# A change to a kernel

A Trainium2 kernel in raw Bass. Each change is traced through the code before it is run; then its result is given, and at the end why.

## The inputs

From the reference program:

~~~python
kernel_name = 'mk_xattn_seq_d2_seqx_r8_a2e3fc'
~~~

The reference program's inputs, by name, type and shape:

~~~text
x: float32 [4, 256, 256]
ctx_2048: float32 [4, 64, 256]
mask_Bx1xSxS2_ff0: float32 [4, 1, 256, 64]
L0_xattn_Wq: float32 [256, 256]
L0_xattn_bq: float32 [256]
L0_xattn_Wk: float32 [256, 64]
L0_xattn_bk: float32 [64]
L0_xattn_Wv: float32 [256, 64]
L0_xattn_bv: float32 [64]
L0_xattn_Wo: float32 [256, 256]
L0_xattn_bo: float32 [256]
L0_xattn_gamma: float32 [256]
L0_xattn_beta: float32 [256]
L1_xattn_ln1_scale: float32 [256]
L1_xattn_ln1_offset: float32 [256]
L1_xattn_wq1: float32 [256, 2048]
L1_xattn_bq1: float32 [2048]
L1_xattn_wk1: float32 [256, 2048]
L1_xattn_bk1: float32 [2048]
L1_xattn_wv1: float32 [256, 2048]
L1_xattn_bv1: float32 [2048]
L1_xattn_wo1: float32 [2048, 256]
L1_xattn_bo1: float32 [256]
L1_xattn_bias_k1: float32 [1, 1, 16, 128]
L1_xattn_bias_v1: float32 [1, 1, 16, 128]
L1_xattn_ln2_scale: float32 [256]
L1_xattn_ln2_offset: float32 [256]
L1_xattn_wq2: float32 [256, 2048]
L1_xattn_bq2: float32 [2048]
L1_xattn_wk2: float32 [256, 2048]
L1_xattn_bk2: float32 [2048]
L1_xattn_wv2: float32 [256, 2048]
L1_xattn_bv2: float32 [2048]
L1_xattn_wo2: float32 [2048, 256]
L1_xattn_bo2: float32 [256]
L1_xattn_bias_k2: float32 [1, 1, 16, 128]
L1_xattn_bias_v2: float32 [1, 1, 16, 128]
L1_xattn_ln_mlp_scale: float32 [256]
L1_xattn_ln_mlp_offset: float32 [256]
L1_xattn_w_fc1: float32 [256, 1024]
L1_xattn_b_fc1: float32 [1024]
L1_xattn_w_fc2: float32 [1024, 256]
L1_xattn_b_fc2: float32 [256]
~~~

## The kernel

This version passes the check below. Parts that the changes do not touch are left out, as marked.

~~~python
from contextlib import ExitStack
from functools import partial
import concourse.bass as bass
from concourse import mybir
F32, F32R = mybir.dt.float32, mybir.dt.float32r
ALU = mybir.AluOpType
ACT = mybir.ActivationFunctionType
AX_X = mybir.AxisListType.X
P = 128
B, S, S2, D = 4, 256, 64, 256
DC = D // P
TILES = B * S // P
# ... lines 13 to 20 left out
LAYERS, H, K = 2, 16, 128
HP = H // 2
KEYS = S2 + 1
CK = B * S2
SLOTS = 4
F = 1024
FC = F // P
# ... lines 28 to 31 left out
W_MAT = W_BV
# ... lines 33 to 37 left out
SPLIT_FROM = H + SLOTS
SCALE0, SCALE1 = HD ** -0.5, K ** -0.5
N_FILLS = 8
WARM_UPS = 12
def some(n):
    return not (isinstance(n, int) and n <= 0)
def kv_of(t):
    return t[:, 0:W_MAT].rearrange("p (a c) -> p a c", a=2)[:, :, 0:D]
# ... lines 46 to 51 left out
def build(nc, x_tok, xT_d, ctxT_d, mask_d, w0_d, cols0_d, rows_d, heads_d, bo_d, ln_d, fc1_d, bfc1_d, fc2_d,
          blockmask_d, ident_d, out_d):
    with ExitStack() as ctx:
# ... lines 55 to 58 left out
        def over(name, shape, where, skip=0, dtype=F32R):
            return nc.alloc_sbuf_tensor_at(name, shape, dtype, offset=place[where] + 4 * skip)
        def pb(name, shape):
            return ctx.enter_context(nc.psum_tensor(name, shape, F32))
        def sem(name):
            return ctx.enter_context(nc.semaphore(name))
# ... lines 65 to 68 left out
        X = sb("X", [P, TILES, D])
        ctxT = sb("ctxT", [P, DC, CK])
# ... lines 71 to 79 left out
        mask = sb("mask", [P, TILES, S2])
# ... lines 81 to 87 left out
        kT0 = sb("kT0", [P, DC, CK])
        kblk = sb("kblk", [P, DC, HT, S2])
        vblk = sb("vblk", [P, B, KVH, CT])
        qT0 = sb("qT0", [P, DC, S])
        scores_sb = sb("scores_sb", [P, 2, NH * S2])
# ... lines 93 to 101 left out
        ring = [sb(f"ring{w}", [P, W_MAT]) for w in range(SLOTS)]
        hcols = sb("hcols", [P, LAYERS * H, HEAD_COLS])
        kv_cols = sb("kv_cols", [P, 2, LAYERS * H])
        bq_now = sb("bq_now", [P, SLOTS])
        kT = sb("kT", [P, SLOTS, CK])
        vT = sb("vT", [P, SLOTS, CK])
        AC = sb("AC", [P, DC + 1, B, H, S2])
        VW = sb("VW", [P, B, HP, D])
# ... lines 110 to 112 left out
        xn = [sb(f"xn{i}", [P, D]) for i in range(2)] + [over("xn2", [P, D], "oT0", 0, F32), over("xn3", [P, D], "y0", 0, F32)]
        hT = [over(f"hT{i}", [P, DC, P], "qT0", i * DC * P, F32) for i in range(2)]
        sx = sb("sx", [P, H, KEYS])
        pxm = sb("pxm", [P, 2, H * KEYS])
        vo0 = over("vo0", [P, 4, P], "pxm", H * KEYS + HP * S2, F32)
        vblk_now = over("vblk_now", [P, KVH, CT], "pxm", HP * KEYS, F32)
        px = pxm[:, 0, :].rearrange("p (h t) -> p h t", t=KEYS)
        pm = pxm[:, 1, 0:H * S2].rearrange("p (h t) -> p h t", t=S2)
        mx = sb("mx", [P, H])
        sm = sb("sm", [P, H])
        rs = sb("rs", [P, H])
        pT = pT0[:, 0:HP, :]
        fc1 = sb("fc1", [P, DC, F])
        first_xn = xn[0:2] + [over(f"first_xn{j}", [P, D], "fc1", j * D, F32) for j in range(2)]
        bfc1 = sb("bfc1", [P, FC])
        fc2 = over("fc2", [P, FC, D], "kT0", 0, F32)
        fc1h, fc1l = over("fc1h", [P, DC, F], "scores_sb"), over("fc1l", [P, DC, F], "fc1")
# ... lines 130 to 135 stand in the diff
        GELUS = 4
        gelu = over("gelu", [P, GELUS, HALF * P], "AC", FC * HALF * P, F32)
        s_banks = pb("s_banks", [P, 4, 512])
        bank4 = pb("bank4", [P, 512])
        bank5 = pb("bank5", [P, 512])
        bank6 = pb("bank6", [P, 512])
        bank7 = pb("bank7", [P, 512])
        s0_ps = s_banks[:, 0:RT, :]
        pT0_ps = bank4[:, :]
# ... lines 145 to 161 left out
        def kT_ps(layer, w):
            return kT_bank[layer][:, w % 2 * CK:w % 2 * CK + CK]
        def vT_ps(layer, w):
            return vT_bank[layer][:, w % 2 * CK:w % 2 * CK + CK]
        def ac_ps(layer, w):
            return ac_bank[layer][w % 2].rearrange("p (c t) -> p c t", c=DC)
        def vw_ps(layer, w):
            return vw_bank[layer][w % 2].rearrange("p (b d) -> p b d", b=2)
        def bqk_ps(layer, w):
            return bqk_bank[layer][:, w % 2 * CK:w % 2 * CK + CK]
# ... lines 172 to 178 left out
        ident_in, bv_in, ln_in = (sem(n) for n in ("ident_in", "bv_in", "ln_in"))
        ctx_in, w0_in, w0v_in, x_in, xt0_in, xt_in, mask_in, const_in, rows_in, mlp_in = (
            sem(n) for n in ("ctx_in", "w0_in", "w0v_in", "x_in", "xt0_in", "xt_in", "mask_in", "const_in", "rows_in", "mlp_in"))
        out_done = sem("out_done")
        fills = sem("fills")
        wkrep_done = sem("wkrep_done")
        ln_stats, ln_mv, ln_eps, ln_rstd, ln_done = (
            sem(n) for n in ("ln_stats", "ln_mv", "ln_eps", "ln_rstd", "ln_done"))
        bqs_done, kT0_mm, kT0_out, v0_mm, v0_out, q0_mm, q0_out, kblk_done = (
            sem(n) for n in ("bqs_done", "kT0_mm", "kT0_out", "v0_mm", "v0_out", "q0_mm", "q0_out", "kblk_done"))
        s0_mm, sc0_done, mx0_done, sub0_done, exp0_done = (
            sem(n) for n in ("s0_mm", "sc0_done", "mx0_done", "sub0_done", "exp0_done"))
        vblk_now_done, vo0_out, pT0_mm, pT0_out, pv0_mm, o0_mm, rden0_done, o0_done, oT0_mm, oT0_out, wo0_mm, y0_done = (
            sem(n) for n in ("vblk_now_done", "vo0_out", "pT0_mm", "pT0_out", "pv0_mm", "o0_mm", "rden0_done", "o0_done", "oT0_mm", "oT0_out",
                             "wo0_mm", "y0_done"))
        xbo_done, z1_done, x1_done = (sem(n) for n in ("xbo_done", "z1_done", "x1_done"))
        w_in = [sem(f"w_in{w}") for w in range(SLOTS)]
        bo_in, hcols0_in, hcols1_in, hcols2_in = (sem(n) for n in ("bo_in", "hcols0_in", "hcols1_in", "hcols2_in"))
        head_of_row_done = sem("head_of_row_done")
        kv_cols_done = sem("kv_cols_done")
# ... lines 199 to 201 left out
        kT_mm, kT_out, vT_mm, vT_out, ac_mm, ac_out, bqk_mm, bqk_out = (
            sem(n) for n in ("kT_mm", "kT_out", "vT_mm", "vT_out", "ac_mm", "ac_out", "bqk_mm", "bqk_out"))
        headcols = sem("headcols")
        vw_mm, vw_even_out, vw_odd_out = (sem(n) for n in ("vw_mm", "vw_even_out", "vw_odd_out"))
        bias_added, out_bias_mm, out_bias_done, xbias_done = (
            sem(n) for n in ("bias_added", "out_bias_mm", "out_bias_done", "xbias_done"))
        hT_mm, hT_out, s_mm, sx_done, mx_done, sub_done, exp_done, sm_done, rs_done, pm_done = (
            sem(n) for n in ("hT_mm", "hT_out", "s_mm", "sx_done", "mx_done", "sub_done", "exp_done", "sm_done",
                             "rs_done", "pm_done"))
        half_mm, half_sx, half_mx, half_sub, half_exp, half_sm, half_rs, half_pm = (
            sem(n) for n in ("half_mm", "half_sx", "half_mx", "half_sub", "half_exp", "half_sm", "half_rs", "half_pm"))
        pT_mm, pT_out, o_mm, x_done = (sem(n) for n in ("pT_mm", "pT_out", "o_mm", "x_done"))
        hTm_mm, hTm_out, g_mm, g_out, y_mm, y_done = (
            sem(n) for n in ("hTm_mm", "hTm_out", "g_mm", "g_out", "y_mm", "y_done"))
# ... lines 216 to 221 stand in the diff
        def fc_quarter(q):
            if q < DC:
                return fc1l[:, q], fc1[:, q], fc1h[:, q]
            at = slice((q - DC) * FC // 2, (q - DC + 1) * FC // 2)
            return fc2l[:, at], fc2[:, at], fc2h[:, at]
        block = ctx.enter_context(nc.Block())
        ROUNDS = LAYERS * H // SLOTS
        HEADS0 = H
        @block.sync
        def _(sp):
            sp.dma_start(ctxT[:], ctxT_d).then_inc(ctx_in, 16)
            sp.dma_start(w0[:, :, 0:D + KVH * HD], w0_d[:, :, 0:D + KVH * HD]).then_inc(w0_in, 16)
            sp.dma_start(ring[0][:], heads_d[0, :, 0:W_MAT]).then_inc(w_in[0], 16)
# ... lines 235 to 238 left out
            sp.dma_start(ring[1][:], heads_d[1, :, 0:W_MAT]).then_inc(w_in[1], 16)
            for w in range(2, SLOTS):
                sp.dma_start(ring[w][:], heads_d[w, :, 0:W_MAT]).then_inc(w_in[w], 16)
# ... lines 242 to 252 left out
            with sp.Fori(1, H // SLOTS + 1) as r:
                for w in range(SLOTS):
                    sp.wait_ge(vw_mm, SLOTS * (r - 1) + w + 1)
                    sp.wait_ge(bias_added, SLOTS * (r - 1) + w + 1)
                    sp.dma_start(ring[w][:], heads_d[bass.ds(SLOTS * r + w, 1), :, 0:W_MAT].rearrange('a p c -> p (a c)'))\
                        .then_inc(w_in[w], 16)
            sp.wait_ge(hT_mm, HALF)
            sp.dma_start(fc1[:], fc1_d).then_inc(mlp_in, 16)
# ... lines 261 to 263 left out
            def keys_values(h):
                w = h % SLOTS
                if h < SPLIT_FROM + SLOTS:
                    sp.wait_ge(vT_mm, h - SLOTS + 1)
                else:
                    sp.wait_ge(w_lo, h - SLOTS - SPLIT_FROM + 1)
                sp.dma_start(kv_of(ring[w]), kv_of(heads_d[h, :, 0:W_MAT])).then_inc(kv_in[w], 16)
            def query_out(h):
                w = h % SLOTS
                sp.wait_ge(vw_mm, h - SLOTS + 1)
                sp.wait_ge(bias_added, h - SLOTS + 1)
                sp.dma_start(qo_of(ring[w]), qo_of(heads_d[h, :, 0:W_MAT])).then_inc(w_in[w], 16)
# ... lines 276 to 286 left out
        def _(pool):
# ... lines 288 to 292 left out
            pool.memset(sx[:, :, S2:KEYS], 0.0).then_inc(fills, 1)
            pool.wait_ge(fills, 6)
            pool.memset(vblk[0:S2, :, :, 2 * HD:2 * HD + 1], 1.0).then_inc(fills, 1)
            pool.wait_ge(fills, 7)
            pool.memset(vblk[S2:P, :, :, 2 * HD + 1:2 * HD + 2], 1.0).then_inc(fills, 1)
            pool.wait_ge(fills, N_FILLS)
            def key_blocks(b):
                pool.wait_ge(s0_mm, 2 * b)
                for c in range(DC):
                    pool.tensor_tensor(
                        kblk[:, c], kT0[:, c, bass.ds(b * S2, S2)].unsqueeze(1).to_broadcast([P, HT, S2]),
                        head_of_row[:, :].unsqueeze(2).to_broadcast([P, HT, S2]), ALU.mult).then_inc(kblk_done, 1)
            def values_of(b):
                if some(b):
# ... lines 307 to 323 left out
            def x_plus_bo(i):
                at = X[:, bass.ds(i, 1), :].rearrange("p a d -> p (a d)")
                pool.tensor_tensor(at, at, rows[:, 0:D], ALU.add).then_inc(xbo_done, 1)
# ... lines 327 to 359 left out
            def x_plus_bias(n, layer):
                pool.wait_ge(ln_done, ln_of1(n) + 1)
                at = X[:, bass.ds(n - layer * TILES, 1), :].rearrange("p a d -> p (a d)")
                pool.tensor_tensor(at, at, bo_rows[:, layer, :], ALU.add).then_inc(xbias_done, 1)
            def columns_of(first, n, layer):
                at = slice(first, first + n)
                diagonal = first * (HEAD_COLS + 1) - layer * H
                bias_v = hcols_flat[:, diagonal:diagonal + (n - 1) * (HEAD_COLS + 1) + 1:HEAD_COLS + 1]
                def column(j):
                    return hcols[:, at, j:j + 1].rearrange("p h c -> p (h c)")
                pool.tensor_tensor(kv_cols[:, C_K, at], column(C_BK), column(C_BIAS_K), ALU.subtract)                    .then_inc(kv_cols_done, 1)
                pool.tensor_tensor(kv_cols[:, C_V, at], column(C_BV), bias_v, ALU.subtract).then_inc(kv_cols_done, 1)
# ... lines 372 to 398 left out
            with pool.Fori(SLOTS + 1, LAYERS * SLOTS) as r:
# ... lines 400 to 409 left out
            def hTm_low(i):
                pool.wait_ge(hTm_hi, i + 1)
                at = slice(i * P, (i + 1) * P)
                pool.tensor_tensor(hTml[:, :, at], hTm[i % 2], hTmh[:, :, at].bitcast(F32), ALU.subtract)\
# ... lines 414 to 427 left out
        def _(act):
# ... lines 429 to 435 left out
            for c in range(DC):
                act.wait_ge(kT0_mm, c + 1)
                nc.scalar.activation(kT0[:, c], s_banks[:, c, 0:CK], ACT.Identity,
                                     bias=cols0[:, DC + c:DC + c + 1]).then_inc(kT0_out, 1)
            def q_out(b):
                if some(b):
# ... lines 442 to 446 left out
            def exp0(i, p, c):
                act.wait_ge(sub0_done, DC * i + c + 1)
                x = sc0[p][:, c * RT * HT * S2:(c + 1) * RT * HT * S2]
                nc.scalar.activation(x, x, ACT.Exp).then_inc(exp0_done, 1)
            def pT0_copy(i, g):
                act.wait_ge(pT0_mm, 4 * i + g + 1)
                if g == 0 and some(i):
                    act.wait_ge(pv0_mm, i)
                nc.scalar.copy(pT0[:, 4 * g:4 * g + 4], pT0_ps.rearrange("p (j t) -> p j t", j=4))\
                    .then_inc(pT0_out, 1)
            def vo0_copy(i):
                act.wait_ge(pv0_mm, i + 1)
                nc.scalar.copy(vo0[:], vo0_ps.rearrange("p (j t) -> p j t", j=4)).then_inc(vo0_out, 1)
            def oT0_copy(i, ps=oT0_ps):
                act.wait_ge(oT0_mm, i + 1)
                nc.scalar.copy(oT0[:], ps.rearrange("p (c t) -> p c t", c=DC)).then_inc(oT0_out, 1)
            def kT_copies(h, w, layer=0):
                act.wait_ge(kT_mm, h + 2)
                for j in range(2):
                    nc.scalar.activation(kT[:, w + j], kT_ps(layer, w + j), ACT.Identity,
                                         bias=kv_cols[:, C_K, bass.ds(h + j, 1)]).then_inc(kT_out, 1)
            def vT_copies(h, w, layer=0):
                act.wait_ge(vT_mm, h + 2)
                for j in range(2):
                    nc.scalar.activation(vT[:, w + j], vT_ps(layer, w + j), ACT.Identity,
                                         bias=kv_cols[:, C_V, bass.ds(h + j, 1)]).then_inc(vT_out, 1)
            def ac_copy(h, hh, w, layer=0):
                act.wait_ge(ac_mm, h + 1)
                nc.scalar.copy(AC[:, 0:DC, :, hh, :].rearrange("p c b a t -> p c b (a t)"),
                               ac_ps(layer, w).rearrange("p c (b t) -> p c b t", b=B)).then_inc(ac_out, 1)
            def bqk_copy(k, hh, layer=0):
                act.wait_ge(bqk_mm, k + 1)
                nc.scalar.copy(AC[:, DC, :, hh, :], bqk_bank[layer].rearrange("p (h b t) -> p b h t", h=2, b=B))\
# ... lines 480 to 482 left out
                nc.scalar.activation(px[:, 0:HP], px[:, 0:HP], ACT.Exp, scale=SCALE1).then_inc(half_exp, 1)
            def vw_odd(h, hp, w, layer=0):
                act.wait_ge(vw_mm, h + 1)
                rows_to = slice(S2 * (w % 2), S2 * (w % 2) + S2)
                nc.scalar.copy(VW[rows_to, 1::2, hp, :].rearrange("p b a d -> p b (a d)"), vw_ps(layer, w)[S2:P])\
                    .then_inc(vw_odd_out, 1)
            def hT_out_of(ps, n, p, layer):
                at = 4 * layer
                for c in range(DC):
# ... lines 492 to 497 stand in the diff
                h1, h2 = SLOTS * b + w1, SLOTS * b + w2
                hp = bass.ds(i, 1)
                next_tile = not (last and p == 1)
                kT_copies(h1, w1)
                pT0_copy(i, 0)
                vT_copies(h1, w1)
                oT0_copy(i - 1)
# ... lines 505 to 510 stand in the diff
                    for n in range(2):
# ... lines 512 to 517 stand in the diff
                pT0_copy(i, 3)
                if next_tile:
                    ac_copy(h2, bass.ds(h2, 1), w2)
                    vw_odd(h2, hp, w2)
                else:
                    first_exp(0)
                if p == 0 and not last:
                    q_out(b + 1)
                vo0_copy(i)
                bqk_copy(i, bass.ds(h1, 2))
                if next_tile:
                    exp0(i + 1, 1 - p, 0)
                else:
                    vw_odd(h1, hp, w1, 2)
                    vw_odd(h2, hp, w2, 2)
            act.wait_ge(bqs_done, 1)
            for c in range(DC):
# ... lines 535 to 538 left out
            kT_copies(0, 0, 2)
            exp0(0, 0, 0)
            vT_copies(0, 0, 2)
            ac_copy(0, bass.ds(0, 1), 0)
            pT0_copy(0, 0)
            vw_odd(0, bass.ds(0, 1), 0)
            pT0_copy(0, 1)
            exp0(0, 0, 1)
            pT0_copy(0, 2)
# ... lines 548 to 553 stand in the diff
            exp0(1, 1, 0)
            act.wait_ge(kv_cols_done, 4)
            tile0(0, 1)
            with act.Fori(1, B - 1) as b:
                tile0(b, 0)
                tile0(b, 1)
            tile0(B - 1, 0, last=True)
            tile0(B - 1, 1, last=True)
            def hT_copies(n, p, layer):
# ... lines 563 to 568 left out
            def pT_copy(n, g):
                act.wait_ge(pT_mm, 2 * n + g + 1)
                if g == 0 and some(n):
                    act.wait_ge(o_mm, n)
                nc.scalar.copy(pT[:, 4 * g:4 * g + 4], pT_ps[g][:, :].rearrange("p (j t) -> p j t", j=4))\
                    .then_inc(pT_out, 1)
            def hTm_copies(i):
                act.wait_ge(hTm_mm, i + 2)
                at = 4 * LAYERS
                for t in range(i, i + 2):
                    if t >= 2:
                        act.wait_ge(hTm_lo, t - 1)
                    for c in range(DC):
                        nc.scalar.activation(hTm[t % 2][:, c], hTm_ps[t][:, c * P:(c + 1) * P],
                                             ACT.Identity, bias=ln_all[:, at + DC + c:at + DC + c + 1],
                                             scale=ln_all[:, at + c:at + c + 1]).then_inc(hTm_out, 1)
                    act.wait_ge(hTm_out, DC * (t + 1))
                    nc.scalar.copy(hTmh[:, :, t * P:(t + 1) * P], hTm[t % 2]).then_inc(hTm_hi, 1)
            def fc_high(q):
                act.wait_ge(mlp_in, 48)
                low, w, high = fc_quarter(q)
                nc.scalar.copy(high, w).then_inc(fc_hi, 1)
# ... lines 591 to 621 left out
            def pair1(k, at, w, last=False, high=None):
                h, hp = 2 * k, bass.ds(at, 1)
                after = (w + 2) % SLOTS
                ac_copy(h, bass.ds(2 * at, 1), w, 1)
                if not last:
                    vw_odd(h, hp, w, 1)
                    kT_copies(h + 2, after, 1)
                if high:
                    high(h + SLOTS, w)
                ac_copy(h + 1, bass.ds(2 * at + 1, 1), w + 1, 1)
                if not last:
                    vw_odd(h + 1, hp, w + 1, 1)
                    vT_copies(h + 2, after, 1)
                if high:
                    high(h + SLOTS + 1, w + 1)
                bqk_copy(k, bass.ds(2 * at, 2), 1)
                if last:
                    for j in range(2):
                        vw_odd(h + j, hp, w + j, 1)
            def high(h, w):
                act.wait_ge(kv_in[w], 4 * (h - w) - 4 * SPLIT_FROM + 16)
                act.wait_ge(vT_mm, h - SLOTS + 1)
                nc.scalar.copy(wh[:, w // 2, w % 2], kv_of(ring[w])).then_inc(w_hi, 1)
            vT_copies(H, 0, 1)
            act.wait_ge(o_mm, TILES)
            nc.scalar.copy(ctxTh[:], ctxT[:]).then_inc(ctx_hi, 1)
            fc_high(3)
            with act.Fori(SLOTS, LAYERS * SLOTS - 1) as r:
# ... lines 650 to 666 left out
        def _(dve):
# ... lines 668 to 677 left out
            for c in range(DC):
                dve.wait_ge(kT0_out, c + 1)
                nc.vector.tensor_tensor(
                    kblk[:, c], kT0[:, c, 0:S2].unsqueeze(1).to_broadcast([P, HT, S2]),
                    head_of_row[:, :].unsqueeze(2).to_broadcast([P, HT, S2]), ALU.mult).then_inc(kblk_done, 1)
            def tile_of(i):
                return X[:, bass.ds(i, 1), :].rearrange("p a d -> p (a d)")
            def ln_moments(x, n):
                if some(n):
# ... lines 687 to 691 left out
            def ln_normal(out, x, n):
                dve.wait_ge(ln_rstd, n + 1)
                nc.vector.tensor_scalar(out, x, mv[:, 0:1], rstd[:], ALU.subtract, ALU.mult).then_inc(ln_done, 1)
# ... lines 695 to 706 left out
            def batch_normal(k):
                first, n = BATCHES[k]
                dve.wait_ge(m_rstd, k + 1)
                for j in range(n):
# ... lines 711 to 714 left out
                    nc.vector.tensor_scalar((first_xn if k == 0 else xn)[j][:], tile_of(first + j), mv4[:, j, 0:1], rstd4[:, j:j + 1],
                                            ALU.subtract, ALU.mult).then_inc(m_done, 1)
            dve.wait_ge(mask_in, 16)
            def half0(p, c):
                return sc0[p][:, c * RT * HT * S2:(c + 1) * RT * HT * S2].rearrange("p (h t) -> p h t", t=S2)
            def max_of0(c):
                return mx0[:, c * RT * HT:(c + 1) * RT * HT]
            def masked0(i, p, c):
# ... lines 723 to 725 left out
                nc.vector.tensor_tensor(
                    half0(p, c).rearrange("p (r g) t -> p r g t", r=RT),
                    s0_ps[:, :, c * HT * S2:(c + 1) * HT * S2].rearrange("p r (g t) -> p r g t", t=S2),
                    mask[:, bass.ds(i, 1), :].unsqueeze(1).to_broadcast([P, RT, HT, S2]), ALU.add)\
                    .then_inc(sc0_done, 1)
            def max0(i, p, c):
                dve.wait_ge(sc0_done, DC * i + c + 1)
                nc.vector.tensor_reduce(max_of0(c), half0(p, c), AX_X, ALU.max).then_inc(mx0_done, 1)
            def sub0(i, p, c):
                dve.wait_ge(mx0_done, DC * i + c + 1)
                nc.vector.tensor_tensor(half0(p, c), half0(p, c), max_of0(c).unsqueeze(2)
                                        .to_broadcast([P, RT * HT, S2]), ALU.subtract).then_inc(sub0_done, 1)
# ... lines 738 to 748 left out
            def residual0(i, ps=wo0_ps):
                dve.wait_ge(wo0_mm, i + 1)
                if some(i):
# ... lines 752 to 757 left out
            def normal0(i):
                if some(i):
                    dve.wait_ge(z1_done, i)
                ln_normal(z0[:], y0[:], i)
            def bias_v_add(h, w, layer):
                dve.wait_ge(w_in[w], (h - w) * 4 + 16)
                column = bias_v_at(h, layer)
                if isinstance(h, int) and h % H == 0:
                    if layer:
                        dve.wait_ge(out_bias_mm, layer)
                    nc.vector.tensor_scalar(bias_acc[:], ring[w][:, W_O:], column, None, ALU.mult)                        .then_inc(bias_added, 1)
                else:
                    dve.wait_ge(bias_added, h)
                    nc.vector.scalar_tensor_tensor(bias_acc[:], ring[w][:, W_O:], column, bias_acc[:],
# ... lines 772 to 777 left out
            def vw_even(h, hp, w, layer=0):
                dve.wait_ge(vw_mm, h + 1)
                rows_to = slice(S2 * (w % 2), S2 * (w % 2) + S2)
                nc.vector.tensor_copy(VW[rows_to, 0::2, hp, :].rearrange("p b a d -> p b (a d)"),
                                      vw_ps(layer, w)[0:S2]).then_inc(vw_even_out, 1)
            def divide(h, done):
                nc.vector.tensor_tensor(pm[:, h, :], px[:, h, 0:S2], rs[:, h].unsqueeze(2)
                                        .to_broadcast([P, HP, S2]), ALU.mult).then_inc(done, 1)
            def add_bqk(h, layer, half, done):
                nc.vector.tensor_tensor(sx[:, h, 0:S2], first_sx_ps[layer][half].rearrange("p (j t) -> p j t", t=S2),
# ... lines 788 to 790 left out
            def subtract(h, done):
                nc.vector.tensor_tensor(px[:, h, :], sx[:, h, :], mx[:, h].unsqueeze(2).to_broadcast([P, HP, KEYS]),
                                        ALU.subtract).then_inc(done, 1)
            def total(h, done):
                nc.vector.tensor_reduce(sm[:, h], px[:, h, :], AX_X, ALU.add).then_inc(done, 1)
            def first_half(layer):
                h0 = slice(0, HP)
# ... lines 798 to 802 left out
                dve.wait_ge(half_mx, layer + 1)
                subtract(h0, half_sub)
            def first_half_weights(layer):
                h0 = slice(0, HP)
                dve.wait_ge(half_exp, layer + 1)
                total(h0, half_sm)
                dve.wait_ge(half_sm, layer + 1)
                nc.vector.reciprocal(rs[:, h0], sm[:, h0]).then_inc(half_rs, 1)
                if layer:
# ... lines 812 to 817 stand in the diff
                h1, h2 = SLOTS * b + w1, SLOTS * b + w2
                hp = bass.ds(i, 1)
                next_tile = not (last and p == 1)
                max0(i, p, 1)
                out0(i - 1, 1 - p)
                sub0(i, p, 1)
                if next_tile:
                    bias_v_add(h1, w1, 0)
                    bias_v_add(h2, w2, 0)
# ... lines 827 to 836 stand in the diff
                        dve.wait_ge(x1_done, HALF)
                        batch_moments(0)
                else:
                    batch_normal(0)
                    residual0(i - 1)
                    moments0(i - 1)
                    normal0(i - 1)
                    first_half(0)
                    bias_v_add(h1, w1, 0)
                    bias_v_add(h2, w2, 0)
                    first_half_weights(0)
            dve.wait_ge(fills, N_FILLS)
            v_ps = v0_ps.rearrange("p (b k d) -> p b k d", b=B, k=KVH)
            bv = rows[:, 4 * D:].rearrange("p (k d) -> p k d", k=KVH).unsqueeze(1).to_broadcast([P, B, KVH, HD])
            for c in range(DC):
# ... lines 852 to 855 left out
            vw_even(0, bass.ds(0, 1), 0)
            dve.wait_ge(bv_in, 16)
            dve.wait_ge(v0_mm, 1)
            for half in range(2):
                part = slice(S2 * half, S2 * half + S2)
                nc.vector.tensor_tensor(vblk[part, :, :, HD * half:HD * half + HD], v_ps[part], bv[part], ALU.add)\
                    .then_inc(v0_out, 1)
            for c in range(DC):
                masked0(1, 1, c)
                bias_v_add(c, c, 0)
# ... lines 866 to 871 stand in the diff
                tile0(b, 0)
                tile0(b, 1)
            tile0(B - 1, 0, last=True)
            tile0(B - 1, 1, last=True)
            def scores_out(n, b):
                dve.wait_ge(s_mm, n + 1)
                nc.vector.tensor_tensor(
                    sx[:, :, 0:S2], sx_ps.rearrange("p r (j t) -> p (r j) t", t=S2),
                    AC[:, DC, bass.ds(b, 1)].rearrange("p a h t -> p (a h) t"), ALU.add).then_inc(sx_done, 1)
# ... lines 881 to 883 left out
                nc.vector.tensor_tensor(px[:], sx[:], mx[:].unsqueeze(2).to_broadcast([P, H, KEYS]), ALU.subtract)\
# ... lines 885 to 890 left out
            def weights(n):
                dve.wait_ge(rs_done, n + 1)
                if some(n):
                    dve.wait_ge(pT_mm, 2 * n)
                nc.vector.tensor_tensor(pm[:], px[:, :, 0:S2], rs[:].unsqueeze(2).to_broadcast([P, H, S2]),
                                        ALU.mult).then_inc(pm_done, 1)
            def first_tile(layer):
                n = layer * TILES
                h1 = slice(HP, H)
                w = SLOTS - 2
# ... lines 901 to 903 left out
                add_bqk(h1, layer, 1, sx_done)
                dve.wait_ge(sx_done, n + 1)
                maximum(h1, mx_done)
                dve.wait_ge(mx_done, n + 1)
                subtract(h1, sub_done)
                for j in range(2):
                    vw_even(heads + j, bass.ds(HP - 1, 1), w + j, 1 if layer else 2)
# ... lines 911 to 913 left out
                total(h1, sm_done)
                dve.wait_ge(sm_done, n + 1)
                nc.vector.reciprocal(rs[:, h1], sm[:, h1]).then_inc(rs_done, 1)
                dve.wait_ge(rs_done, n + 1)
                divide(h1, pm_done)
# ... lines 919 to 922 left out
            def attention(layer):
                n0 = layer * TILES
                heads = layer * H + H
                def pair(b, first=False, last=False):
                    for p in range(2):
# ... lines 928 to 949 left out
                        if last and p == 1 and not mlp:
                            dve.wait_ge(rs_done, n + 1)
                            dve.wait_ge(pT_mm, 2 * n)
                            divide(slice(0, HP), half_pm)
                            divide(slice(HP, H), pm_done)
# ... lines 955 to 969 left out
            def low(h, w):
                dve.wait_ge(w_hi, h - SPLIT_FROM + 1)
                nc.vector.tensor_tensor(wl[:, w // 2, w % 2], kv_of(ring[w]), wh[:, w // 2, w % 2].bitcast(F32),
                                        ALU.subtract).then_inc(w_lo, 1)
            def pair1(k, at, w, split=True):
                h, hp = 2 * k, bass.ds(at, 1)
                for j in range(2):
                    bias_v_add(h + j, w + j, 1)
                    vw_even(h + j, hp, w + j, 1)
                    if split:
                        low(h + SLOTS + j, w + j)
            dve.wait_ge(hcols2_in, 16)
            dve.wait_ge(ctx_hi, 1)
            nc.vector.tensor_tensor(ctxTl[:], ctxT[:], ctxTh[:].bitcast(F32), ALU.subtract).then_inc(ctx_lo, 1)
            def fc_low(q):
                dve.wait_ge(fc_hi, q + 1)
                low, w, high = fc_quarter(q)
                nc.vector.tensor_tensor(low, w, high.bitcast(F32), ALU.subtract).then_inc(fc_lo, 1)
# ... lines 988 to 1001 left out
            with dve.Fori(SLOTS + 1, LAYERS * SLOTS - 1) as r:
# ... lines 1003 to 1006 left out
            for j in range(2):
                bias_v_add(LAYERS * H - 2 + j, SLOTS - 2 + j, 1)
            first_half_weights(1)
            attention(1)
            def gelu_parts(k):
# ... lines 1012 to 1017 left out
                nc.vector.tensor_tensor(gTl[:, f], gelu[:, k % GELUS], gTh[:, f].bitcast(F32), ALU.subtract)\
# ... lines 1019 to 1039 left out
        def _(pe):
            def mm(out, lhsT, rhs, k=0, n=1, **kw):
                return nc.tensor.matmul(out, lhsT, rhs, start=(k == 0), stop=(k == n - 1), **kw)
            def mm3(out, lhsT, rhs, k=0, n=1, **kw):
                (ah, al), (bh, bl) = lhsT, rhs
                nc.tensor.matmul(out, ah, bh, start=(k == 0), stop=False, **kw)
                nc.tensor.matmul(out, al, bh, start=False, stop=False, **kw)
                return nc.tensor.matmul(out, ah, bl, start=False, stop=(k == n - 1), **kw)
# ... lines 1048 to 1053 left out
            for m in range(DC):
                for c in range(DC):
                    last = mm(s_banks[:, m, 0:CK], wk_rep[:, c, m * P:(m + 1) * P], ctxT[:, c], c, DC)
                last.then_inc(kT0_mm, 1)
            def q0(b, i=None):
# ... lines 1059 to 1062 left out
                else:
                    pe.wait_ge(xt_in, 16)
                    if some(i):
                        pe.wait_ge(y0_done, i)
                for m in range(DC):
                    for c in range(DC):
                        last = mm(ps[m], w0[:, c, m * P:(m + 1) * P], xT[:, c, bass.ds(b * S, S)], c, DC,
                                  skip_group_check=True)
                    last.then_inc(q0_mm, 1)
            q0(0)
            def s0(i, p):
# ... lines 1074 to 1076 left out
                if some(i):
                    pe.wait_ge(sc0_done, DC * i)
                    pe.wait_ge(kT_out, 2 * i)
                    pe.wait_ge(vT_out, 2 * i)
                else:
                    pe.wait_ge(kT0_out, DC)
                for c in range(DC):
                    for t in range(RT):
                        rows_of = slice(t * ROWS, (t + 1) * ROWS)
                        last = mm(s0_ps[:, t, c * HT * S2:(c + 1) * HT * S2], qT0[rows_of, c, p * P:(p + 1) * P],
                                  kblk[rows_of, c].rearrange("p g t -> p (g t)"), skip_group_check=True)
                last.then_inc(s0_mm, 1)
            def turn0(i, p, g):
                if g % 2 == 0:
                    pe.wait_ge(exp0_done, DC * i + g // 2 + 1)
                if some(4 * i + g):
                    pe.wait_ge(pT0_out, 4 * i + g)
                if g == 0 and some(i):
# ... lines 1095 to 1099 left out
            def values0(i, b):
                pe.wait_ge(pT0_out, 4 * i + 4)
                pe.wait_ge(vblk_now_done, b + 1)
                for hp in range(NH // 2):
                    j, at = hp % 4, hp // 4
                    last = mm(vo0_ps[j * CT:(j + 1) * CT, at * P:(at + 1) * P], vblk_now[:, hp * 2 // G, :], pT0[:, hp],
                              skip_group_check=True)
                last.then_inc(pv0_mm, 1)
            def turn_back0(i):
                pe.wait_ge(vo0_out, i + 1)
                if some(i):
# ... lines 1111 to 1119 left out
            def wo0(i, ps=wo0_ps):
                pe.wait_ge(oT0_out, i + 1)
                for c in range(DC):
                    last = mm(ps, oT0[:, c], w0[:, c, D + 2 * KVH * HD:], c, DC, skip_group_check=True)
                last.then_inc(wo0_mm, 1)
            def keys(h, w, layer=0):
                pe.wait_ge(w_in[w], (h - w) * 4 + 16)
                if some(h):
                    pe.wait_ge(kT_out, h - w % 2)
                if layer == 0:
                    pe.wait_ge(sc0_done, h - w % 2 + DC)
                for c in range(DC):
                    last = mm(kT_ps(layer, w), ring[w][:, W_K + c * K:W_K + (c + 1) * K], ctxT[:, c], c, DC,
                              skip_group_check=True)
                last.then_inc(kT_mm, 1)
            def vals(h, w, layer=0):
                if some(h):
                    pe.wait_ge(vT_out, h - w % 2)
                for c in range(DC):
# ... lines 1139 to 1144 stand in the diff
                for c in range(DC):
                    at = slice(c * K, (c + 1) * K)
                    last = mm3(kT_ps(1, w), (wh[:, w // 2, w % 2, 0, at], wl[:, w // 2, w % 2, 0, at]),
                               (ctxTh[:, c], ctxTl[:, c]), c, DC, skip_group_check=True)
                last.then_inc(kT_mm, 1)
            def vals3(h, w):
                pe.wait_ge(vT_out, h - w % 2)
                for c in range(DC):
                    at = slice(c * K, (c + 1) * K)
                    last = mm3(vT_ps(1, w), (wh[:, w // 2, w % 2, 1, at], wl[:, w // 2, w % 2, 1, at]),
                               (ctxTh[:, c], ctxTl[:, c]), c, DC, skip_group_check=True)
                last.then_inc(vT_mm, 1)
            def ac(h, w, layer=0):
                pe.wait_ge(kT_out, h + 1)
                if layer == 1:
                    pe.wait_ge(w_in[w], (h - w) * 4 + 16)
                if layer == 1:
                    pe.wait_ge(ac_out, h - 1)
                elif some(h):
                    pe.wait_ge(ac_out, h)
                for j in range(DC):
                    last = mm(ac_ps(layer, w)[:, j], ring[w][:, W_QT + j * P:W_QT + (j + 1) * P], kT[:, w],
                              skip_group_check=True)
                last.then_inc(ac_mm, 1)
            def bqk(k, h, w, layer=0):
                pe.wait_ge(headcols, k + 1)
                if some(k):
# ... lines 1172 to 1174 left out
                for j in range(2):
                    last = mm(bqk_ps(layer, w + j), bq_now[:, w + j:w + j + 1].to_broadcast([P, P]), kT[:, w + j], skip_group_check=True)
                last.then_inc(bqk_mm, 1)
            def vw(h, w, layer=0):
                pe.wait_ge(vT_out, h + 1)
                if layer == 1:
                    pe.wait_ge(vw_even_out, h - 1)
# ... lines 1182 to 1184 left out
                elif some(h):
                    pe.wait_ge(vw_even_out, h)
                    pe.wait_ge(vw_odd_out, h)
                for pair_of in range(2):
                    at = slice(pair_of * P, (pair_of + 1) * P)
                    last = mm(vw_ps(layer, w)[:, pair_of], vT[:, w, at], ring[w][:, W_O:], skip_group_check=True)
                last.then_inc(vw_mm, 1)
# ... lines 1192 to 1200 left out
            def first_scores(layer, half):
# ... lines 1202 to 1204 left out
                if layer == 0:
                    pe.wait_ge(sc0_done, DC * TILES)
                elif half == 0:
                    pe.wait_ge(x_done, n)
                else:
                    pe.wait_ge(vT_out, LAYERS * H)
                for c in range(DC):
                    last = mm(first_sx_ps[layer][half], hT[0][:, c],
                              AC[:, c, 0, half * HP:(half + 1) * HP, :].rearrange("p h t -> p (h t)"), c, DC)
                last.then_inc(s_mm if half else half_mm, 1)
            def tile0(b, p, last=False):
                i = 2 * b + p
# ... lines 1217 to 1230 stand in the diff
                ac(h1, w1)
                if next_tile:
                    s0(i + 1, 1 - p)
                    wo0(i - 1)
                else:
                    wo0(i - 1)
                    pe.wait_ge(vT_out, H)
                    for n in range(2):
                        hT_turn(first_hT_ps[n], n, n)
                turn0(i, p, 2)
                if next_tile:
                    vw(h1, w1)
                ac(h2, w2)
                if not next_tile:
                    first_scores(0, 0)
                turn0(i, p, 3)
                if next_tile:
                    vw(h2, w2)
# ... lines 1249 to 1251 left out
                if not next_tile:
                    pe.wait_ge(hT_out, 2 * DC)
                bqk(i, h1, w1)
            def context_values():
                wv = slice(D + KVH * HD, D + 2 * KVH * HD)
                pe.wait_ge(w0v_in, 16)
                for b in range(B):
                    for half in range(2):
                        for c in range(DC):
                            last = mm(v0_ps[S2 * half:S2 * half + S2, b * KVH * HD:(b + 1) * KVH * HD],
                                      ctxT[:, c, b * S2:(b + 1) * S2], w0[:, c, wv], c, DC)
                last.then_inc(v0_mm, 1)
            s0(0, 0)
            keys(0, 0, 2)
            keys(1, 1, 2)
            vals(0, 0, 2)
            vals(1, 1, 2)
            ac(0, 0)
            pe.wait_ge(ident_in, 16)
            pe.wait_ge(kT_out, 2)
            turn0(0, 0, 0)
            context_values()
            pe.wait_ge(vT_out, 2)
            vw(0, 0)
            turn0(0, 0, 1)
            s0(1, 1)
            turn0(0, 0, 2)
            ac(1, 1)
            turn0(0, 0, 3)
            vw(1, 1)
            pe.wait_ge(v0_out, 2)
# ... lines 1283 to 1288 stand in the diff
                tile0(b, 1)
            tile0(B - 1, 0, last=True)
            tile0(B - 1, 1, last=True)
            def hT_turn_ahead(n, p):
                pe.wait_ge(hT_out, DC * n)
                hT_turn(hT_ps, n, p)
            def scores(n, p, b):
                pe.wait_ge(hT_out, DC * n + DC)
                if some(n):
                    pe.wait_ge(sx_done, n)
# ... lines 1299 to 1304 left out
            def half_turn(n, g):
                if some(n):
                    pe.wait_ge(pT_out, 2 * n)
                for j in range(4):
                    hp = 4 * g + j
                    last = nc.tensor.transpose(pT_ps[g][:, j * P:(j + 1) * P],
                                               pm[:, 2 * hp:2 * hp + 2, :].rearrange("p h t -> p (h t)"), ident[:])
# ... lines 1312 to 1328 left out
            def values(n, b, halfway=None):
                if some(n):
                    pe.wait_ge(x_done, n)
                for hp in range(HP):
                    if halfway and hp == HP // 2:
                        halfway()
                    if hp % 4 == 0:
                        pe.wait_ge(pT_out, 2 * n + hp // 4 + 1)
                    last = mm(o_ps, pT[:, hp], VW[:, bass.ds(b, 1), hp, :].rearrange("p a d -> p (a d)"), hp, HP)
# ... lines 1338 to 1349 left out
            def fc1_product(half, f):
# ... lines 1351 to 1355 left out
                for c in range(DC):
                    w, t = slice(f * P, (f + 1) * P), slice(half * HALF * P, (half + 1) * HALF * P)
                    last = mm3(g_ps[f % 2], (fc1h[:, c, w], fc1l[:, c, w]), (hTmh[:, c, t], hTml[:, c, t]), c, DC)
                last.then_inc(g_mm, 1)
            def attention(layer):
                n0 = layer * TILES
                heads = layer * H + H
                def pair(b, first=False, last=False):
                    n = n0 + 2 * b
                    mlp = last and layer + 1 == LAYERS
                    for p in range(2):
                        if p == 0:
# ... lines 1368 to 1372 left out
                            if first:
                                if layer == 0:
                                    turn_o0(TILES - 1, 1, last_oT0_ps)
                                pe.wait_ge(vw_even_out, heads)
# ... lines 1377 to 1379 left out
                        elif not mlp:
                            for w in range(2):
                                vals(heads + w, w, layer + 1)
# ... lines 1383 to 1394 left out
                        if last and p == 0 and not mlp:
                            for w in range(2):
                                keys(heads + w, w, layer + 1)
# ... lines 1398 to 1408 left out
                for j in range(2):
                    vw(heads - 2 + j, SLOTS - 2 + j, 1 if layer else 2)
# ... lines 1411 to 1418 left out
            def pair1(k, w, ahead=False, last=False, split=True):
                h, after = 2 * k, (w + 2) % SLOTS
                keys_of, vals_of = (keys3, vals3) if split else (partial(keys, layer=1), partial(vals, layer=1))
# ... lines 1422 to 1442 left out
            with pe.Fori(SLOTS, LAYERS * SLOTS - 2) as r:
# ... lines 1444 to 1449 left out
            for half in range(TILES // HALF):
# ... lines 1451 to 1456 left out
                for j, f in order:
# ... lines 1458 to 1462 left out
                    t = slice(j * P, (j + 1) * P)
                    last = mm3(y_ps[i % len(y_ps)], (gTh[:, f, t], gTl[:, f, t]), (fc2h[:, f], fc2l[:, f]), f, FC)
                    if f == FC - 1:
                        last.then_inc(y_mm, 1)
def kernel(**inputs):
# ... lines 1468 to 1479 left out
    for i in range(LAYERS):
        def get(name):
            return a[f"{p1}{name}{i + 1}"]
        for at, name in ((W_K, "wk"), (W_V, "wv")):
            heads[i, :, :, at:at + D] = get(name).reshape(DC, P, H, K).transpose(2, 1, 0, 3).reshape(H, P, D)
        heads[i, :, :, W_QT:W_QT + D] = get("wq").reshape(D, H, K).transpose(1, 2, 0)
        heads[i, :, :, W_O:W_O + D] = get("wo").reshape(H, K, D)
        for h in range(H):
            heads[i, h, :, W_BV + h] = get("bias_v").reshape(H, K)[h]
        for j, name in enumerate(("bk", "bq", "bias_k", "bv")):
            heads[i, :, :, W_COL + j] = get(name).reshape(H, K)
# ... lines 1491 to 1493 left out
    arrays = {
        "x_tok": x.reshape(TILES, P, D).transpose(1, 0, 2),
        "xT": rows_by_chunk(x.reshape(-1, D).T),
        "ctxT": rows_by_chunk(c.reshape(-1, D).T),
        "mask": a["mask_Bx1xSxS2_ff0"].reshape(TILES, P, S2).transpose(1, 0, 2),
# ... lines 1499 to 1505 left out
        "fc1": rows_by_chunk(a[p1 + "w_fc1"]),
# ... lines 1507 to 1522 left out
~~~

## The check

Each version is built for the chip and then run in the instruction-level simulator with its race detector on. The run must end, and the outputs must be finite and agree with the reference within bounds. A version can fail by a data race, a semaphore race, a deadlock, NaN or inf, wrong values, a read of memory that it has not written, or a refusal by the build. The simulator fills memory that was never written with NaN and refuses most reads of bytes that still belong to an earlier tile.

## Change 1, to the kernel above

~~~diff
--- before.py
+++ after.py
@@ -130,6 +130,8 @@
         fc2h, fc2l = over("fc2h", [P, FC, D], "scores_sb", DC * F), over("fc2l", [P, FC, D], "kT0")
         wh, wl = (over(n, [P, SLOTS // 2, 2, 2, D], where) for n, where in (("wh", "xT"), ("wl", "mask")))
         ctxTh, ctxTl = over("ctxTh", [P, DC, CK], "z0"), over("ctxTl", [P, DC, CK], "o0_0")
+        w0h, w0l = (over(n, [P, 2, 2, D], "fc1", i * F) for i, n in enumerate(("w0h", "w0l")))
+        ctx0h, ctx0l = (over(n, [P, DC, CK], "pxm", i * H * KEYS) for i, n in enumerate(("ctx0h", "ctx0l")))
         hTm = [z[:].rearrange("p (c t) -> p c t", c=DC) for z in (z0, z1)]
         hTmh, hTml = over("hTmh", [P, DC, B * S], "xT"), over("hTml", [P, DC, B * S], "mask")
         gTh, gTl = over("gTh", [P, FC, HALF * P], "ring0"), over("gTl", [P, FC, HALF * P], "AC")
@@ -216,6 +218,7 @@
         xb2_done = sem("xb2_done")
         kv_in = [sem(f"kv_in{w}") for w in range(SLOTS)]
         ctx_hi, ctx_lo, w_hi, w_lo = (sem(n) for n in ("ctx_hi", "ctx_lo", "w_hi", "w_lo"))
+        ctx0_hi, ctx0_lo, w0_hi, w0_lo = (sem(n) for n in ("ctx0_hi", "ctx0_lo", "w0_hi", "w0_lo"))
         fc_hi, fc_lo, hTm_hi, hTm_lo, g_hi, g_lo = (
             sem(n) for n in ("fc_hi", "fc_lo", "hTm_hi", "hTm_lo", "g_hi", "g_lo"))
         m_stats, m_mv, m_eps, m_rstd, m_done = (sem(n) for n in ("m_stats", "m_mv", "m_eps", "m_rstd", "m_done"))
@@ -492,6 +495,11 @@
                     nc.scalar.activation(hT[p][:, c], ps[:, c * P:(c + 1) * P], ACT.Identity,
                                          bias=ln_all[:, at + DC + c:at + DC + c + 1],
                                          scale=ln_all[:, at + c:at + c + 1]).then_inc(hT_out, 1)
+            def high0(h, w):
+                act.wait_ge(w_in[w], (h - w) * 4 + 16)
+                if some(h - 2):
+                    act.wait_ge(vT_mm, h - w % 2)
+                nc.scalar.copy(w0h[:, w % 2], kv_of(ring[w])).then_inc(w0_hi, 1)
             def tile0(b, p, last=False):
                 i = 2 * b + p
                 w1, w2 = 2 * p, 2 * p + 1
@@ -505,6 +513,8 @@
                 pT0_copy(i, 1)
                 exp0(i, p, 1)
                 ac_copy(h1, bass.ds(h1, 1), w1)
+                if next_tile:
+                    high0(h1 + 2, (w1 + 2) % SLOTS)
                 if not next_tile:
                     act.wait_ge(ln_in, 16)
                     act.wait_ge(hT_mm, 2)
@@ -512,6 +522,7 @@
                         hT_out_of(first_hT_ps[n], n, n, 0)
                 pT0_copy(i, 2)
                 if next_tile:
+                    high0(h2 + 2, (w2 + 2) % SLOTS)
                     vw_odd(h1, hp, w1)
                 else:
                     ac_copy(h2, bass.ds(h2, 1), w2)
@@ -548,6 +559,9 @@
             ac_copy(1, bass.ds(1, 1), 1)
             pT0_copy(0, 3)
             vw_odd(1, bass.ds(0, 1), 1)
+            nc.scalar.copy(ctx0h[:], ctxT[:]).then_inc(ctx0_hi, 1)
+            for w in range(2, SLOTS):
+                high0(w, w)
             q_out(1)
             vo0_copy(0)
             bqk_copy(0, bass.ds(0, 2))
@@ -812,6 +826,10 @@
                     dve.wait_ge(pT_mm, 2 * layer * TILES)
                 dve.wait_ge(half_rs, layer + 1)
                 divide(h0, half_pm)
+            def low0(h, w):
+                dve.wait_ge(w0_hi, h - 1)
+                nc.vector.tensor_tensor(w0l[:, w % 2], kv_of(ring[w]), w0h[:, w % 2].bitcast(F32), ALU.subtract)\
+                    .then_inc(w0_lo, 1)
             def tile0(b, p, last=False):
                 i = 2 * b + p
                 w1, w2 = 2 * p, 2 * p + 1
@@ -827,10 +845,12 @@
                     masked0(i + 1, 1 - p, 0)
                     residual0(i - 1)
                     vw_even(h1, hp, w1)
+                    low0(h1 + 2, (w1 + 2) % SLOTS)
                     masked0(i + 1, 1 - p, 1)
                     moments0(i - 1)
                     max0(i + 1, 1 - p, 0)
                     normal0(i - 1)
+                    low0(h2 + 2, (w2 + 2) % SLOTS)
                     sub0(i + 1, 1 - p, 0)
                     vw_even(h2, hp, w2)
                     if last:
@@ -866,6 +886,10 @@
             max0(1, 1, 0)
             sub0(1, 1, 0)
             vw_even(1, bass.ds(0, 1), 1)
+            dve.wait_ge(ctx0_hi, 1)
+            nc.vector.tensor_tensor(ctx0l[:], ctxT[:], ctx0h[:].bitcast(F32), ALU.subtract).then_inc(ctx0_lo, 1)
+            for w in range(2, SLOTS):
+                low0(w, w)
             tile0(0, 1)
             dve.wait_ge(hcols1_in, 16)
             with dve.Fori(1, B - 1) as b:
@@ -1139,6 +1163,22 @@
                     last = mm(vT_ps(layer, w), ring[w][:, W_V + c * K:W_V + (c + 1) * K], ctxT[:, c], c, DC,
                               skip_group_check=True)
                 last.then_inc(vT_mm, 1)
+            def keys0(h, w):
+                pe.wait_ge(w0_lo, h - 1)
+                pe.wait_ge(kT_out, h - w % 2)
+                pe.wait_ge(sc0_done, h - w % 2 + DC)
+                for c in range(DC):
+                    at = slice(c * K, (c + 1) * K)
+                    last = mm3(kT_ps(0, w), (w0h[:, w % 2, 0, at], w0l[:, w % 2, 0, at]), (ctx0h[:, c], ctx0l[:, c]), c, DC,
+                               skip_group_check=True)
+                last.then_inc(kT_mm, 1)
+            def vals0(h, w):
+                pe.wait_ge(vT_out, h - w % 2)
+                for c in range(DC):
+                    at = slice(c * K, (c + 1) * K)
+                    last = mm3(vT_ps(0, w), (w0h[:, w % 2, 1, at], w0l[:, w % 2, 1, at]), (ctx0h[:, c], ctx0l[:, c]), c, DC,
+                               skip_group_check=True)
+                last.then_inc(vT_mm, 1)
             def keys3(h, w):
                 pe.wait_ge(w_lo, h - SPLIT_FROM + 1)
                 pe.wait_ge(kT_out, h - w % 2)
@@ -1217,14 +1257,14 @@
                 w1, w2 = 2 * p, 2 * p + 1
                 h1, h2 = SLOTS * b + w1, SLOTS * b + w2
                 next_tile = not (last and p == 1)
-                keys(h1, w1)
-                keys(h2, w2)
+                keys0(h1, w1)
+                keys0(h2, w2)
                 if p:
                     pe.wait_ge(q0_out, DC * (b + 1 if last else b + 2))
                 turn_back0(i - 1)
                 turn0(i, p, 0)
-                vals(h1, w1)
-                vals(h2, w2)
+                vals0(h1, w1)
+                vals0(h2, w2)
                 turn_o0(i - 1, 1 - p)
                 turn0(i, p, 1)
                 pe.wait_ge(bqk_out, i)
@@ -1283,6 +1323,7 @@
             q0(1, 0)
             values0(0, 0)
             bqk(0, 0, 0)
+            pe.wait_ge(ctx0_lo, 1)
             tile0(0, 1)
             with pe.Fori(1, B - 1) as b:
                 tile0(b, 0)
~~~

### Trace

1. The hunks in order.
- Overlays: `w0h`, `w0l` = [P,2,2,D] on `fc1` at words 0 and 1024; `ctx0h`, `ctx0l` = [P,DC,CK] on `pxm` at words 0 and 1040.
- Semaphores `ctx0_hi, ctx0_lo, w0_hi, w0_lo`.
- ACT: `high0` copies K and V of `ring[w]` into `w0h[:, w % 2]`, called twice per tile; the preamble makes `ctx0h` and `high0(2,2)`, `high0(3,3)`.
- DVE: `low0` writes `w0l[:, w % 2]`, called twice per tile with a next one; the preamble makes `ctx0l` and `low0` for 2 and 3.
- PE: `keys0`, `vals0` use `mm3` and replace `keys`, `vals` in `tile0`; `pe.wait_ge(ctx0_lo, 1)` comes before the first tile.

2. Sizes. `w0h` holds 2*2*256 = 1024 words, and so does `w0l`; `fc1` has 2*1024 = 2048. They fit exactly. CK = 4*64 = 256, so `ctx0h` is 512 words, at 0..511 of `pxm`. `ctx0l` covers 1040..1551. `vo0` begins at `H * KEYS + HP * S2` = 1040+512 = 1552, so it touches without overlap. `vblk_now` begins at 8*65 = 520, above `ctx0h`. The new operands are SBUF, fp32 in and F32R out, with `bitcast(F32)` on the read, a legal form for ACT and DVE; the matmul operands are all F32R.

3. Counts. Head 2 gives `w0_hi` = 1 and head 3 gives 2; `low0` waits for `h - 1` and `keys0` waits for `w0_lo` at `h - 1`. In tile i = 1, keys0(2) waits for 1 and keys0(3) for 2. A middle tile (b=2, p=0) handles heads 8 and 9 and prepares 10 and 11 in rings 2 and 3; `w_in[2]` must be (10-2)*4+16 = 48, that is the third load. In tile (3,0), heads 14 and 15 are the last prepared; tile (3,1) prepares none. The counts agree.

4. Is a slot of `w0h` overwritten while its former head is still read? high0(h) waits for `vT_mm` at `h - w % 2`. For head 4 that is 4, so vals0(2) and vals0(3) are complete, and keys0 precedes them on PE. For head 5 it is also 4. The same wait covers `w0l`, because low0(h) waits for high0(h). Closed.

5. Is `ring[w]` refilled under the new ACT and DVE reads? The SP load waits for `vw_mm` of the old head. vw(h) follows vals0(h) and keys0(h), and keys0(h) waited for `w0_lo` at h-1, after both reads. PE no longer waits for `w_in` itself in these keys, but `w0_lo` comes after `w0_hi`, which comes after ACT's `w_in` wait, so ac(h) and vw(h) still read loaded bytes. Closed.

6. Deadlock? In tile i, ACT at high0(2i+2) needs a load whose condition is vw and bias of head 2i-2, both from the previous tile. high0(2i+3) needs `pT0_copy(i, 2)`, which needs PE turn0(i,p,2), which needs `exp0(i, p, 1)`; DVE's sub0(i,p,1) for that stands at the tile's start. DVE's low0(2i+3) precedes `sub0(i + 1, 1 - p, 0)`, but ACT uses that only at the tile's end. In the preamble, ACT's high0(2) and high0(3) need only the initial loads and `vT_mm` 2. No cycle in the printed lines.

7. `mm3` groups: `start` only at k = 0 of the first product, and each half of the bank finishes its group before the next begins, so no open partial sum is cleared. Closed by `start=(k == 0)` and the order of calls.

8. The end of `ctx0h`: first_half(0) writes `px[:, 0:8]`, words 0..519. Its `add_bqk` consumes `first_scores(0, 0)`, which PE issues after vals0(15) in the last tile. The Trainium skill states that matmuls start and complete in program order, so that score's completion covers vals0. The pm half is written later still. The exact wait is in left-out lines, but the data dependence needs it.

9. The end of `w0h`: which other names lie on `fc1`? `first_xn = xn[0:2] + [over(f"first_xn{j}", [P, D], "fc1", j * D, F32) for j in range(2)]`. So first_xn[2] is words 0..255 and first_xn[3] is words 256..511. `w0h[:, 0, 0]` is 0..255 (K of an even head) and `w0h[:, 0, 1]` is 256..511 (V of an even head). Head 14 occupies slot 0 in the last tile.

10. Who writes first_xn[2] and [3]? `batch_normal(0)` writes `(first_xn if k == 0 else xn)[j][:]` for j in range(n). The definition of BATCHES is left out, but `rstd4` and `mv4` hold four tiles, `first_xn` has four entries, `batch_moments(0)` follows `x1_done, HALF`, and the fc1 load waits for `hT_mm, HALF`, which guards these bytes. So n = 4 is well supported.

11. Is that write ordered after vals0(14, 2)? PE in tile 7 runs keys0(14), keys0(15), `turn_back0(i - 1)`, turn0(7,1,0), then vals0(14), vals0(15), then `turn_o0(i - 1, 1 - p)`. DVE in tile 7 runs max0(7,1,1), out0(6), sub0(7,1,1), then directly `batch_normal(0)`.
out0(6) depends on `turn_back0(6)`, so keys0(14) is complete and first_xn[2] is safe. It cannot depend on turn_o0(6), which consumes its result. sub0 waits only for `mx0_done`, a DVE semaphore. `batch_normal` waits for `m_rstd`, from the statistics of tiles 0..3, started in tile 6.
None of these waits follows vals0(14). PE can stand at turn0(7,1,0), waiting for exp0, while DVE writes words 256..511; vals0(14) then reads `w0h[:, 0, 1]`.

12. Could another wait close it? The `vT_mm` waits are on ACT, whose tile lines show no m_rstd work, so its vT_copies(14) does not gate DVE here. Lines 711 to 714 inside `batch_normal` are left out; in the earlier kernel nothing printed read the fc1 bytes at this point. The fc1 load itself, by `hT_mm, HALF`, is later than all vals0 and is safe. `w0l`, at 1024..2047, does not meet first_xn.

13. Counts, slot reuse, ring reuse and the pxm overlay hold. The fault found is DVE's first_xn[3] write against PE's vals0(14) read of the same 256 words, with no ordering in the printed code. The expected report is a data race in the last layer-0 tile; the left-out waits are the remaining doubt.

Verdict before the run: it fails with a data race (chance of passing: 22 in 100).

### Result

The version failed with a data race.

~~~text
RaceCondition: Single-core race (core 0)
WRITE(first_xn1_56) without proper synchronization with prior op READ(w0h_66) which is PE instruction #629, but this WRITE is only synchronized with PE instructions through #622.
Prior Instruction I-3426 :  PE Matmult out=[dt.float32@s_banks_set+1536:[[2048, 128], [1, 256]]] in=[dt.float32r@ctx0l_69_set:[[512, 128], [1, 256]], dt.float32r@w0h_66_set+256:[[1024, 128], [1, 128]]] start_tensor_calc=False stop_tensor_calc=False tile_size=(128, 128) tile_position=(0, 0) 
Current Instruction I-1896 : DVE TensorScalarPtr out=[dt.float32@first_xn1_56_set:[[256, 128], [1, 256]]] in=[dt.float32@X_set+768:[[2048, 128], [1, 256]], dt.float32@mv4_set+6:[[8, 128], [1, 1]], dt.float32@rstd4_set+3:[[4, 128], [1, 1]]] op0=AluOpType.subtract reverse0=False op1=AluOpType.mult reverse1=False apply_transpose=False is_tensor_scalar_addr=False is_scalar_tensor_tensor=False is_tensor_tensor_scan=False negate_second_output=False  update:S[m_done]++1
~~~

## Trying a fix

Step 11 found it: `first_xn1_56` is first_xn[3], with `rstd4_set+3` giving j = 3. The DVE write is ordered only through PE #622, while PE #629, a vals0 product, reads `w0h_66_set+256`, head 14's V. The DVE needs a wait for `vT_mm`.

~~~diff
--- before.py
+++ after.py
@@ -858,4 +858,5 @@
                         batch_moments(0)
                 else:
+                    dve.wait_ge(vT_mm, H)
                     batch_normal(0)
                     residual0(i - 1)
~~~

Count H = 16 comes with vals0(15), so every PE read of `w0h` is done before the overlay is written. The added risk is a deadlock, but keys0 and vals0 of heads 14 and 15 need sums, scores and lows that the DVE finished in tile 6, and out0(6) stands before the wait. Later uses of `pxm` and the fc1 load follow scores or turns behind these products. A second hidden fault in left-out lines remains possible. Chance of passing: 86 in 100.

The patched version passed the check.

The pass confirms that a wait on `vT_mm` before `batch_normal(0)` orders the overlay write; the patched version was not run on a chip. It cures the fault and keeps the whole change. The order is slightly wider than needed: 15 already covers vals0(14), and only the fourth trip writes words 256..511. The overlap of `batch_normal(0)` with the last vals0 products is given up.

## Why change 1 failed

Before the change, nothing printed read the `fc1` words at this point, so the writes of `batch_normal(0)` to them needed no order after an earlier PE read. The overlay gave those words a PE reader that comes before the write.

The rule comes from the Trainium skill's architecture overview: engines run independently, and unsynchronised access to the same memory is a real hazard. A chip could therefore multiply by normalised x in place of V weights, depending on timing (not run).

The trace in hindsight. The forecast was right, by the real cause. Step 11 decided it, building on the overlay arithmetic of step 9. Step 1's "called twice per tile" for `high0` is loose, since both calls stand under `if next_tile:` and the last tile makes none, as step 3 says. Recounted: 1024+1024 = 2048 words on `fc1`; 1040+512 = 1552 for `vo0`; (10-2)*4+16 = 48; head 14 has w = 2, hence slot 0. Step 10 inferred four tiles in the batch without the definition of BATCHES; the message's j = 3 settles it. Step 11's claim that out0(6) follows turn_back0(6) and step 12's doubt about unseen waits rested on left-out lines; synchronisation only through #622 is consistent with the first and settles the second. Step 12's "The `vT_mm` waits are on ACT" is incomplete: SP's `keys_values` also has `sp.wait_ge(vT_mm, h - SLOTS + 1)`, but it stands before a ring load and, by the message, does not order this DVE write. Step 8 leaned on left-out waits too; neither run tests it, because in the patched version the new `vT_mm` wait also stands before `first_half(0)` on DVE.

To carry over. When a new buffer is overlaid on a region, list every other name on those words, including early users such as `first_xn`, and check that the next writer is ordered, directly or through other engines, after the last read on every engine that reads them, not merely after an earlier instruction of that engine. Check the new buffer's first write against the older names in the same way.
